# A change to a kernel

A Trainium2 kernel in Tile for eight cores. Each change is traced through the code before it is run; then its result is given, and at the end why.

## The inputs

From the reference program:

~~~python
kernel_name = 'mk_seq_postln_d2_jaxref_r4_ca66f6'
~~~

The reference program's inputs, by name, type and shape, before any split over the cores:

~~~text
L0_attn_x: bfloat16 [8, 1024, 256]
L0_attn_Wq: bfloat16 [256, 256]
L0_attn_bq: bfloat16 [256]
L0_attn_Wk: bfloat16 [256, 256]
L0_attn_bk: bfloat16 [256]
L0_attn_Wv: bfloat16 [256, 256]
L0_attn_bv: bfloat16 [256]
L0_attn_Wo: bfloat16 [256, 256]
L0_attn_bo: bfloat16 [256]
L0_ffn_controller: bfloat16 [256, 16, 4]
L0_ffn_f1: bfloat16 [256, 16, 4, 64]
L0_ffn_f2: bfloat16 [16, 4, 64, 256]
L0_ffn_bias: bfloat16 [16, 4, 64]
L1_attn_Wqkv: bfloat16 [768, 256]
L1_attn_Wproj: bfloat16 [256, 256]
L1_attn_bproj: bfloat16 [256]
L1_ffn_router_prob: bfloat16 [4, 512, 4]
L1_ffn_norm_w: bfloat16 [256]
L1_ffn_norm_b: bfloat16 [256]
L1_ffn_q_w: bfloat16 [256, 256]
L1_ffn_q_b: bfloat16 [256]
L1_ffn_k_w: bfloat16 [256, 256]
L1_ffn_k_b: bfloat16 [256]
L1_ffn_v_w: bfloat16 [256, 256]
L1_ffn_v_b: bfloat16 [256]
L1_ffn_o_w: bfloat16 [256, 256]
L1_ffn_o_b: bfloat16 [256]
~~~

## The kernel

This version passes the check below. Parts that the changes do not touch are left out, as marked.

~~~python
from contextlib import ExitStack
import numpy as np
import concourse.bass as bass
from concourse import mybir
F32 = mybir.dt.float32
F16 = mybir.dt.float16
BF16 = mybir.dt.bfloat16
I32 = mybir.dt.int32
F32R = mybir.dt.float32r
ACTF = mybir.ActivationFunctionType
ALU = mybir.AluOpType
AX = mybir.AxisListType
PSUM = bass.MemoryType.PSUM
GATHER = True
SAFE = False
MAN = {mybir.EngineType.PE}
DUP = 0
PEM = ()
WARM0 = 7
CHECK = True
FORCE = 0.0
PR1 = 1
JF2 = 0
JF1 = 0
DVM = (0,)
def input_shard_spec():
    return {"L0_attn_x": (("core_a", "core_b", "hbm"), None, None)}
def _tables():
    import ml_dtypes
    r = np.arange(32)
    f = 1.0 / 10000.0 ** ((r % 8) / 8.0)
    s = np.arange(1024)
# ... lines 33 to 35 left out
    rope = np.tile(rope, (4, 1)).astype(np.float32)
# ... lines 37 to 50 left out
    c16 = np.concatenate([ident, np.tile(early[:, None], (1, 4, 1)).reshape(128, 256)], 1).astype(np.float16)
    h2 = (p % 64 < 32).astype(np.float32)
    tie = np.tile(np.linspace(0.0, 1e-6, 16).astype(np.float32)[None], (128, 1))
# ... lines 54 to 57 left out
def kernel(tc, ins, outs):
# ... lines 59 to 64 left out
    V, S, G, T = nc.vector, nc.scalar, nc.gpsimd, nc.tensor
    SP = nc.sync
    with tc.tile_pool(name="const", bufs=1) as cp:
        x = cp.tile([128, 8, 256], BF16, name="x")
        xin = ins["L0_attn_x"][0].rearrange("(t p) d -> p t d", p=128)
        cb = cp.tile([128, 904], BF16, name="cb")
        raw = {}
        def load_w(name, ap_, eng):
            t = cp.tile([128, 2, 256], BF16, name="raw_" + name)
            eng.dma_start(t[:], ap_.rearrange("(c p) d -> p c d", p=128))
            raw[name] = t
        SP.dma_start(cb[:, 0:392], cb_d[:, 0:392])
# ... lines 77 to 81 left out
        rows = cp.tile([1, len(names), 256], BF16, name="rows")
        R = {}
        for i, n in enumerate(names):
            nc.gpsimd.dma_start(rows[0:1, i], ins[n][:].unsqueeze(0))
            R[n] = rows[0:1, i]
        cf = cp.tile([128, 534], F32, name="cf")
        SP.dma_start(cf[:, 0:22], cf_d[:, 0:22])
        rope = cp.tile([128, 1024], F32, name="rope")
        SP.dma_start(rope[:, 0:512], rope_d[:, 0:512])
        SP.dma_start(x[:, 4:8], xin[:, 4:8])
        c16t = cp.tile([128, 384], F16, name="c16t")
# ... lines 93 to 95 left out
        WT = {}
        def load_wT(name, ap_):
            r = ap_.shape[0]
            t = cp.tile([128, 2, r], BF16, name="T_" + name)
            for dc in range(2):
                SP.dma_start_transpose(out=t[:, dc], in_=ap_[:, dc * 128:(dc + 1) * 128])
            WT[name] = t
# ... lines 103 to 107 left out
        ctrl = cp.tile([128, 2, 2, 64], BF16, name="ctrl")
# ... lines 109 to 111 left out
        f1 = cp.tile([128, 2, 4096], BF16, name="f1")
        f1in = ins["L0_ffn_f1"].rearrange("(c p) n e f -> p c (n e f)", p=128)
        f2 = cp.tile([128, 32, 256], BF16, name="f2")
# ... lines 115 to 119 left out
        fb = cp.tile([32, 128], BF16, name="fb")
# ... lines 121 to 126 left out
        busy = cp.tile([128, 512], BF16, name="busy")
        V.memset(busy[:], 1.0)
        id16 = c16t[:, 0:128]
        cap = cp.tile([128, 256], BF16, name="cap")
        V.tensor_scalar(cap[:], cb[:, 392:648], -1.0, None, ALU.is_ge)
# ... lines 132 to 136 left out
        dupr = cp.tile([128, 128], F32R, name="dupr")
        V.tensor_copy(dupr[:], dup)
        ones = cp.tile([1, 512], BF16, name="ones")
        V.memset(ones[:], 1.0)
        ones32 = cp.tile([128, 32], BF16, name="ones32")
        V.memset(ones32[:], 1.0)
        shift0 = cp.tile([128, 1], F32, name="shift0")
        V.memset(shift0[:], 36.0)
        mh = cp.tile([128, 1], F32, name="mh")
# ... lines 146 to 148 left out
def _prep_and_run(env):
    class E:
        pass
    o = E()
    o.__dict__.update(env)
    o.prep = {}
    _body(o, SAFE, True)
    if CHECK:
        with o.tc.If(o.redo > 0):
            _body(o, True, False)
def _body(o, safe, first):
    tc, nc, ins, outs = o.tc, o.nc, o.ins, o.outs
    V, S, G, T, SP, cp = o.V, o.S, o.G, o.T, o.SP, o.cp
    R, WT, ident, id16, ones, bd, bd8 = o.R, o.WT, o.ident, o.id16, o.ones, o.bd, o.bd8
    x, rope, mh, prep = o.x, o.rope, o.mh, o.prep
    tag = "s" if safe else ""
    with (
        tc.tile_pool(name="act" + tag, bufs=1) as ap,
        tc.tile_pool(name="work" + tag, bufs=2) as wp,
        ExitStack() as es0,
        ExitStack() as es1,
        tc.tile_pool(name="ps_s" + tag, bufs=2, space=PSUM) as pss,
        tc.tile_pool(name="ps_m" + tag, bufs=2, space=PSUM) as psm,
    ):
        man = ExitStack()
        man.enter_context(tc.manual_schedule(engines=MAN))
        a0 = es0.enter_context(tc.tile_pool(name="act0" + tag, bufs=1))
        w0 = es0.enter_context(tc.tile_pool(name="work0" + tag, bufs=2))
        es00 = es0.enter_context(ExitStack())
        wa = es00.enter_context(tc.tile_pool(name="worka" + tag, bufs=2))
        def ps32(cols=512, tag="m"):
            return psm.tile([128, 512], F32, name=tag, tag=tag, bufs=2 if tag == "m" else 1)[:, 0:cols]
        def ps16(dt, tag="m"):
            return psm.tile([128, 1024], dt, name=tag, tag=tag, bufs=2 if tag == "m" else 1)
        def psS():
            return pss.tile([128, 2, 2, 256], F32, name="S", tag="S")
        def ps1S():
            return psS().rearrange("p a b q -> p a (b q)")[:, 0]
        def evac(out, in_, eng):
            if eng == "v":
                V.tensor_copy(out, in_)
            else:
                S.activation(out, in_, ACTF.Copy)
        def col(ps, row_ap):
            T.matmul(ps, lhsT=row_ap, rhs=ones[0:1, 0:1], start=True, stop=True)
        xT = a0.tile([128, 2, 1024], BF16, name="xT", tag="xT")
        def trans_tokens(dst, src, t0, n, idn, dt, eng, tag="m"):
            ps = ps16(dt, tag)
            pv = ps[:, 0:2 * n * 128].rearrange("p (d t e) -> p d t e", d=2, t=n)
            for i in range(n):
                for dc in range(2):
                    T.transpose(pv[:, dc, i], src[:, t0 + i, dc * 128:(dc + 1) * 128], idn)
            evac(dst[:, :, t0 * 128:(t0 + n) * 128].rearrange("p d (t e) -> p d t e", e=128), pv, eng)
        def transpose_perm(name):
            rw = o.raw[name]
            wt = cp.tile([128, 2, 16, 32], BF16, name="P_" + name)
            ps = ps16(BF16)
            pv = ps[:, 0:512].rearrange("p (d c e) -> p d c e", d=2, c=2)
            for dc in range(2):
                for c in range(2):
                    T.transpose(pv[:, dc, c], rw[:, c, dc * 128:(dc + 1) * 128], ident)
            src = ps[:, 0:512].rearrange("p (h i) -> p h i", i=16)
            dst = wt[:].rearrange("p d h i -> p (d h) i")
            V.tensor_copy(dst[:, :, 0:16], src)
            S.activation(dst[:, :, 16:24], src[:, :, 8:16], ACTF.Copy)
            S.activation(dst[:, :, 24:32], src[:, :, 0:8], ACTF.Copy)
            return wt
        def junk(ps, n):
            for _ in range(n):
                T.matmul(ps, lhsT=o.busy[:, 0:128], rhs=o.busy[:, 0:ps.shape[1]], start=True, stop=True)
        def warm(n):
            st = ps1S()
            for _ in range(n):
                T.matmul(st, lhsT=o.busy[:, 0:128], rhs=o.busy[:], start=True, stop=True)
        if first:
            warm(WARM0)
            prep["WkP"] = transpose_perm("Wk")
            bP = cp.tile([1, 2, 16, 32], BF16, name="bP")
            for i, n in enumerate(("L0_attn_bk", "L0_attn_bq")):
                bsrc = R[n].rearrange("a (h i) -> a h i", i=16)
                V.tensor_copy(bP[:, i, :, 0:16], bsrc)
                V.tensor_copy(bP[:, i, :, 16:24], bsrc[:, :, 8:16])
                V.tensor_copy(bP[:, i, :, 24:32], bsrc[:, :, 0:8])
        trans_tokens(xT, x, 0, 4, ident, BF16, "v")
        if first:
            prep["WqP"] = transpose_perm("Wq")
# ... lines 235 to 238 left out
            bqk = prep["bqk"] = cp.tile([128, 8], F32, name="bqk")
            V.tensor_copy(bqk[:], psb[:, 0:8])
        bqk, WkP, WqP = prep["bqk"], prep["WkP"], prep["WqP"]
        trans_tokens(xT, x, 4, 4, ident, BF16, "s")
        q_hat = a0.tile([128, 4, 1024], F32R, name="q_hat")
        k_hat = a0.tile([128, 4, 1024], F32R, name="k_hat")
        vaug = a0.tile([128, 8, 16, 17], F16, name="vaug")
        G.memset(vaug[:, :, :, 16:17], 1.0)
        kneg = a0.tile([128, 4], F32, name="kneg")
        xb = wa.tile([128, 8, 256], F32, name="xb", bufs=1)
        def proj_a(W, which, g, half, pool_path, ps):
# ... lines 250 to 253 left out
            ab = w0.tile([128, 512], F32R, name="ab", tag="ab", bufs=3)
            b = bqk[:, which * 4 + g:which * 4 + g + 1]
            if pool_path:
                qb = wa.tile([128, 512], F32, name="qb", bufs=2)
                S.activation(qb[:], ps, ACTF.Identity, bias=b)
                G.tensor_tensor(ab[:], qb[:], rope[:, sl], ALU.mult)
            else:
                V.scalar_tensor_tensor(ab[:], ps, b, rope[:, sl], ALU.add, ALU.mult)
            return sl, ab
        def proj_k(g, half, ps):
            sl, ab = proj_a(WkP, 0, g, half, False, ps)
            yield
            ps2 = ps32()
            T.matmul(ps2, lhsT=o.dupr[:], rhs=ab[:], start=True, stop=True)
            if half == 0 and safe:
                G.memset(kneg[:, g:g + 1], 0.0)
            elif half == 0:
                km = w0.tile([128, 1], F32, name="km", bufs=4)
                V.tensor_reduce(km[:], ps2, AX.X, ALU.max, apply_absolute_value=True)
                V.tensor_scalar(kneg[:, g:g + 1], km[:], o.nkeep, None, ALU.mult)
            S.activation(k_hat[:, g, sl], ps2, ACTF.Identity, bias=kneg[:, g:g + 1], scale=o.keep)
            yield
        def proj_q(g, half, ps):
            sl, ab = proj_a(WqP, 1, g, half, half == 0, ps)
            yield
            ps2 = ps32()
            T.matmul(ps2, lhsT=o.dupr[:], rhs=ab[:], start=True, stop=True)
            V.tensor_scalar(q_hat[:, g, sl], ps2, o.floor, None, ALU.max)
            if half == 0:
                V.tensor_tensor(q_hat[:, g, 0:64], q_hat[:, g, 0:64], o.early[:, g], ALU.mult)
            yield
        def project_v(t):
            ps = ps32(256)
            for dc in range(2):
                T.matmul(ps, lhsT=xT[:, dc, t * 128:(t + 1) * 128], rhs=WT["Wv"][:, dc, :], start=dc == 0, stop=dc == 1)
            evac(vaug[:, t, :, 0:16], ps.rearrange("p (h i) -> p h i", i=16), "s")
        def pipelined(jobs, lag):
            run = []
            for f in jobs:
                g = f()
                next(g)
                run.append(g)
                if len(run) > lag:
                    next(run.pop(0))
                yield
            for g in run:
                next(g)
            yield
        h0 = [ps1S, ps1S, lambda: ps32(tag="o"), lambda: ps32(tag="y")] * 2
        for _ in pipelined([(lambda g=g, f=f, i=i: f(g, 0, h0[2 * g + i]())) for g in range(4) for i, f in enumerate((proj_k, proj_q))], 2):
            pass
        def startup2():
            n = 0
            for _ in pipelined([(lambda g=g, f=f: f(g, 1, ps32(tag="o" if f is proj_k else "y"))) for g in range(4) for f in (proj_k, proj_q)], 2):
                if n % 2:
                    project_v(n // 2)
                yield
                n += 1
            for t in range(4, 8):
                project_v(t)
            if first:
# ... lines 315 to 317 left out
                bvc = cp.tile([128, 2], BF16, name="bvc")
                V.tensor_copy(bvc[:], psb2[:, 0:2])
                psr = ps32()
                for dc in range(2):
                    T.matmul(psr[0:1, 0:256], lhsT=bvc[:, dc:dc + 1], rhs=WT["Wo"][:, dc, :], start=dc == 0, stop=False)
                T.matmul(psr[0:1, 0:256], lhsT=ones[0:1, 0:1], rhs=R["L0_attn_bo"], start=False, stop=True)
                bo2 = prep["bo2"] = cp.tile([1, 256], F16, name="bo2")
                V.tensor_copy(bo2[:], psr[0:1, 0:256])
            psx = ps32(256)
            T.matmul(psx, lhsT=ones[0:1, 0:128], rhs=prep["bo2"][:], start=True, stop=True)
            for i in range(0, 8, 2):
                V.tensor_tensor(xb[:, i:i + 2], x[:, i:i + 2], psx.unsqueeze(1).to_broadcast([128, 2, 256]), ALU.add)
            yield
        def rsqrt_eps(out, var):
            t = wp.tile([128, 1], F32, name="lnv", bufs=4)
            G.tensor_scalar(t[:], var, 1e-5, None, ALU.add)
            G.tensor_tensor(out, t[:], mh[:], ALU.pow)
        def layernorm(pss_, outs_, eng="v", extras=None):
            n = len(pss_)
            st = wp.tile([128, n, 6], F32, name="st", tag="st%d" % n, bufs=3)
            mv = wp.tile([128, n, 2], F32, name="mv", tag="mv%d" % n, bufs=3)
            rs = wp.tile([128, n], F32, name="rs", tag="rs%d" % n, bufs=3)
            for i in range(n):
                V.bn_stats(st[:, i], pss_[i])
            for i in range(n):
                V.bn_aggr(mv[:, i], st[:, i])
            mhn = mh[:].to_broadcast([128, n])
            t = wp.tile([128, n], F32, name="lnv", tag="lnv%d" % n, bufs=3)
            V.tensor_scalar(t[:], mv[:, :, 1], 1e-5, None, ALU.add)
            G.tensor_tensor(rs[:], t[:], mhn, ALU.pow)
            if eng != "v":
                nb = wp.tile([128, n], F32, name="nb", tag="nb%d" % n, bufs=3)
                V.scalar_tensor_tensor(nb[:], mv[:, :, 0], -1.0, rs[:], ALU.mult, ALU.mult)
            for i in range(n):
                if eng == "v" or (eng == "b" and i % 2):
                    V.tensor_scalar(outs_[i], pss_[i], mv[:, i, 0:1], rs[:, i:i + 1], ALU.subtract, ALU.mult)
                else:
                    S.activation(outs_[i], pss_[i], ACTF.Identity, bias=nb[:, i:i + 1], scale=rs[:, i:i + 1])
            if extras is not None:
                v3 = wp.tile([128, 2, n], F32, name="v3", tag="v3%d" % n, bufs=3)
                V.tensor_tensor(v3[:, 0], rs[:], rs[:], ALU.mult)
                V.tensor_scalar(v3[:, 0], v3[:, 0], -1e-5, 1.0 + 1e-5, ALU.mult, ALU.add)
                G.tensor_tensor(v3[:, 1], v3[:, 0], mhn, ALU.pow)
                for i in range(n):
                    V.tensor_scalar(extras[i], outs_[i], v3[:, 1, i:i + 1], None, ALU.mult)
        x1 = a0.tile([128, 8, 256], F16, name="x1")
        Z0 = ap.tile([128, 8, 16], F32, name="Z0")
        zst = ap.tile([128, 2, 6], F32, name="zst")
        G.memset(zst[:], 1.0)
        def zstat(n, z):
            M = z.shape[0]
            V.tensor_reduce(zst[0:M, 0, n:n + 1], z, AX.XY if len(z.shape) > 2 else AX.X, ALU.max)
            V.tensor_reduce(zst[0:M, 1, n:n + 1], z, AX.XY if len(z.shape) > 2 else AX.X, ALU.min)
        recZ0 = ap.tile([128, 8, 16], F32, name="recZ0")
        Ptiles = {}
        nrow = wa.tile([128, 1024], BF16, name="nrow", bufs=1) if safe else None
        if safe:
            G.memset(nrow[:], 0.0)
        def row_max(i):
            k0 = max(i - 1, 0) * 128
            w = i * 128 + 128 - k0
            nm = wa.tile([128, 4, 4], F32, name="nm", bufs=2)
            for gp in range(2):
                for rp in range(2):
                    st = psS()
                    for ri in range(2):
                        T.matmul(st[:, ri, :, 0:w], lhsT=ident, rhs=o.mask2[:, :, 256 - w:256], start=True, stop=False)
                    for gi in range(2):
                        for ri in range(2):
                            r, g = 2 * rp + ri, 2 * gp + gi
                            T.matmul(st[:, ri, gi, 0:w], lhsT=q_hat[32 * r:32 * r + 32, g, i * 128:i * 128 + 128],
                                     rhs=k_hat[32 * r:32 * r + 32, g, k0:k0 + w], start=False, stop=gi == 1, tile_position=(32 * r, 0))
                    for ri in range(2):
                        V.tensor_reduce(nm[:, 2 * gp:2 * gp + 2, 2 * rp + ri], st[:, ri, :, 0:w], AX.X, ALU.max)
            nb = wa.tile([128, 16], BF16, name="nmb", bufs=2)
# ... lines 393 to 396 left out
        def scores(j):
            w = 256 if j < 7 else 128
            P = wa.tile([128, 2, 2, 2, 2, 256], BF16, name="P", bufs=3)
            Ptiles[j] = P
            yield from scores_(j, w, P)
# ... lines 402 to 433 left out
        def attn_out(i):
# ... lines 435 to 447 left out
            att = w0.tile([128, 16, 16], F16, name="att")
# ... lines 449 to 454 left out
            attT = wp.tile([128, 2, 128], F16, name="attT", bufs=2)
# ... lines 456 to 460 left out
            y = w0.tile([128, 256], F32, name="y0")
# ... lines 462 to 464 left out
        x2 = ap.tile([128, 8, 256], F16, name="x2")
        x2T = ap.tile([128, 2, 1024], F16, name="x2T")
        pTs, p32s = [], []
        x1Tt = []
        def router(half):
            if half == 0:
                x1Tt.append(a0.tile([128, 2, 1024], F16, name="x1T", tag="xT"))
                pTs.append(a0.tile([128, 1024], F16, name="pT"))
                p32s.append(a0.tile([128, 8, 128], F16, name="p32"))
# ... lines 474 to 481 left out
            L = w0.tile([128, 32, 16], F32, name="L", tag="ab", bufs=3)
            V.tensor_tensor(L[:], psl.rearrange("p (g t) -> p g t", t=16), o.tie.unsqueeze(1).to_broadcast([128, 32, 16]), ALU.add)
            mx = w0.tile([128, 32], F32, name="mx")
# ... lines 485 to 497 left out
        def pair(i):
            if i % 2 == 0:
                return [ps32(tag="o"), ps32(tag="y")]
            st = psS().rearrange("p a b q -> p a (b q)")
            return [st[:, 0], st[:, 1]]
# ... lines 503 to 515 left out
        def ffn(wf):
            pT = pTs[0]
            selT = wf.tile([128, 2, 64, 64], F16, name="selT", tag="big", bufs=2)
# ... lines 519 to 522 left out
            inner = wf.tile([128, 32, 64], F16, name="inner")
# ... lines 524 to 540 left out
            intT = wf.tile([128, 2, 64, 64], F16, name="intT", tag="big", bufs=2)
# ... lines 542 to 553 left out
            intN = wf.tile([128, 32, 256], F16, name="intN", tag="big", bufs=2)
            def ins_(c):
                pt = ps16(F16)
                for gq in range(4):
                    for dc in range(2):
                        gp = c * 4 + gq
                        T.transpose(pt[:, gq * 256 + dc * 128:gq * 256 + dc * 128 + 128],
                                    intT[:, dc, 2 * gp:2 * gp + 2].rearrange("p a e -> p (a e)"), id16)
                evac(intN[:, c * 4:c * 4 + 4].rearrange("p a b -> p (a b)"), pt[:], "v" if c % 2 == 0 else "s")
            def comb(t):
                py = ps32(tag="y" if t % 4 else "o").rearrange("p (t d) -> p t d", t=2)
                for k in range(2):
                    T.matmul(py[:, k], lhsT=ident, rhs=x1[:, t + k], start=k == 0, stop=False)
                for k in range(2):
                    for r in range(4):
                        T.matmul(py[32 * r:32 * r + 32, k], lhsT=pT[:, (t + k) * 128 + 32 * r:(t + k) * 128 + 32 * r + 32],
                                 rhs=intN[:, (t + k) * 4 + r], start=False, stop=k == 1, tile_position=(0, 32 * r))
                layernorm([py[:, 0], py[:, 1]], [x2[:, t], x2[:, t + 1]], "b")
            def x2t(t):
                trans_tokens(x2T, x2, t, 2, id16, F16, "v")
                l1_kv(t)
                l1_kv(t + 1)
            for f, i in ((ins_, 0), (ins_, 1), (ins_, 2), (comb, 0), (ins_, 3), (ins_, 4), (comb, 2), (ins_, 5), (x2t, 0), (ins_, 6), (comb, 4),
                         (ins_, 7), (x2t, 2), (comb, 6), (l1_q, 0), (x2t, 4), (x2t, 6), (l1_q, 1)):
                f(i)
            yield
        def segs(e):
            return [(0, 128), (1, 128)] if e == 0 else [(0, 256 >> e)]
        def prep1():
            psw = ps32()
            for i, n in enumerate(("L1_ffn_norm_w", "L1_ffn_norm_b")):
                for dc in range(2):
                    col(psw[:, i * 2 + dc:i * 2 + dc + 1], R[n][:, dc * 128:(dc + 1) * 128])
            wcol = cp.tile([128, 2], F32, name="wcol")
            V.tensor_copy(wcol[:], psw[:, 0:2])
            bm = cp.tile([128, 2, 4], BF16, name="bm")
# ... lines 590 to 593 left out
            for n in ("q_w", "k_w"):
                wd = prep[n] = cp.tile([128, 2, 8, 2, 32], F16, name="S_" + n)
# ... lines 596 to 598 left out
            wd = prep["v_w"] = cp.tile([128, 2, 256], F16, name="S_v_w")
            for dc in range(2):
                V.tensor_scalar(wd[:, dc], WT["v_w"][:, dc], wcol[:, dc:dc + 1], None, ALU.mult)
            yield
            psq = ps32()
            for i, n in enumerate(("q", "k")):
                for oc in range(2):
                    c = psq[:, i * 8 + oc * 4:i * 8 + oc * 4 + 4]
                    T.matmul(c, lhsT=R["L1_ffn_%s_b" % n][:, oc * 128:(oc + 1) * 128], rhs=ones[0:1, 0:4], start=True, stop=False)
                    for dc in range(2):
                        T.matmul(c, lhsT=WT[n + "_w"][:, dc, oc * 128:(oc + 1) * 128], rhs=bm[:, dc], start=False, stop=dc == 1)
            bcols = cp.tile([128, 2, 2, 4], F32, name="bcols")
            V.tensor_copy(bcols[:].rearrange("p a b c -> p (a b c)"), psq[:, 0:16])
            kc = cp.tile([128, 2, 4], F32, name="kc")
            V.tensor_tensor(kc[:], bcols[:, 1], bcols[:, 1, :, 0:1].to_broadcast([128, 2, 4]), ALU.subtract)
            psd = ps32()
            for i in range(2):
                T.matmul(psd[:, i * 8:i * 8 + 8], lhsT=o.dqm[:, 0, i], rhs=bcols[:, 0].rearrange("p a b -> p (a b)"), start=True, stop=True)
                T.matmul(psd[:, 16 + i * 8:24 + i * 8], lhsT=o.dqm[:, 1, i], rhs=kc[:].rearrange("p a b -> p (a b)"), start=True, stop=True)
            bqk2 = prep["bqk2"] = cp.tile([128, 2, 2, 2, 4], F32, name="bqk2")
            V.tensor_copy(bqk2[:].rearrange("p a b c d -> p (a b c d)"), psd[:, 0:32])
            yield
            vbr = prep["vbr"] = cp.tile([4, 256], F16, name="vbr")
            pv_ = ps32()
            T.matmul(pv_[0:4, 0:256], lhsT=ones[0:1, 0:4], rhs=R["L1_ffn_v_b"], start=True, stop=False)
            for dc in range(2):
                T.matmul(pv_[0:4, 0:256], lhsT=bm[:, dc], rhs=WT["v_w"][:, dc, :], start=False, stop=dc == 1)
            V.tensor_copy(vbr[:], pv_[0:4, 0:256])
            yield
        phiq = ap.tile([128, 2, 1024], F16, name="phiq")
        vv = ap.tile([128, 8, 2, 129], F16, name="vv")
        phik = ap.tile([128, 8, 256], F16, name="phik")
        G.memset(vv[:, :, :, 128:129], 1.0)
        def phi(out, ps, n):
            e = wp.tile([128, 512], F16, name="phie", bufs=3)
            S.activation(e[:, 0:n], ps, ACTF.Relu, scale=-1.0)
            S.activation(e[:, 0:n], e[:, 0:n], ACTF.Exp, scale=-1.0)
            V.scalar_tensor_tensor(out, ps, 0.0, e[:, 0:n], ALU.max, ALU.add)
        pkvs = []
        def l1_kv(t):
            ps = ps1S()
            for dc in range(2):
                T.matmul(ps, lhsT=x2T[:, dc, t * 128:(t + 1) * 128], rhs=WT["Wqkv"][:, dc, 256:768], start=dc == 0, stop=dc == 1)
            phi(phik[:, t], ps[:, 0:256], 256)
            evac(vv[:, t, :, 0:128], ps[:, 256:512].rearrange("p (c e) -> p c e", c=2), "v" if t % 2 else "s")
        def l1_sum():
            pkv = ps32(258, "o").rearrange("p (c e) -> p c e", c=2)
            for t in range(8):
                for cc in range(2):
                    T.matmul(pkv[:, cc], lhsT=phik[:, t, cc * 128:(cc + 1) * 128], rhs=vv[:, t, cc], start=t == 0 and cc == 0, stop=t == 7 and cc == 1)
            return pkv
        def l1_q(half):
            sl = slice(half * 512, half * 512 + 512)
            for cc in range(2):
                ps = ps32()
                for dc in range(2):
                    T.matmul(ps, lhsT=WT["Wqkv"][:, dc, cc * 128:(cc + 1) * 128], rhs=x2T[:, dc, sl], start=dc == 0, stop=dc == 1)
                phi(phiq[:, cc, sl], ps, 512)
        def adv(gen, n=1):
            for _ in range(n):
                next(gen, None)
        su, pr1 = startup2(), prep1()
        ro = router(0)
        if safe:
            adv(su, 99)
            for i in range(8):
                row_max(i)
        ao = [attn_out(i) for i in range(8)]
        for it in range(9):
            sc = scores(it) if it < 8 else iter(())
            for u in range(4):
                adv(sc)
                if it < 2:
                    adv(su, 2)
                if u == 0 and it >= 2:
                    adv(ao[it - 2])
                if u in (1, 2) and it >= 1:
                    adv(ao[it - 1])
                if u == 3 and it >= 2:
                    adv(ao[it - 2])
                if it >= 6 and u == 3:
                    adv(ro)
        adv(ao[7], 9)
        man.close()
        es00.close()
        with tc.tile_pool(name="workf" + tag, bufs=1, reuse_waits="tile") as wf:
            adv(router(1), 9)
            if first and PR1:
                adv(pr1, 9)
            ff = ffn(wf)
            adv(ff, 3)
            if first:
                adv(pr1, 9)
            adv(ff, 99)
        pkv = l1_sum()
        es0.close()
        a1 = es1.enter_context(tc.tile_pool(name="act1" + tag, bufs=1, reuse_waits="tile"))
        w1 = es1.enter_context(tc.tile_pool(name="work1" + tag, bufs=2, reuse_waits="tile"))
        kvb = a1.tile([128, 2, 136], F16, name="kvb")
# ... lines 698 to 700 left out
        x3 = a1.tile([128, 8, 256], F16, name="x3")
        xh = a1.tile([128, 8, 256], F16, name="xh")
        xhT = a1.tile([128, 2, 1024], F16, name="xhT")
        def l1_out():
            pd = ps32(128, "y").rearrange("p (t c e) -> p t c e", t=8, c=2)
            for t in range(8):
                for cc in range(2):
                    T.matmul(pd[:, t, cc], lhsT=phiq[:, cc, t * 128:(t + 1) * 128], rhs=kvb[:, cc, 128:136], start=True, stop=True)
            den = w1.tile([128, 8, 2, 8], F32, name="den", bufs=1)
            V.tensor_scalar(den[:], pd, 1e-6 / 1024.0, None, ALU.add)
            V.reciprocal(den[:], den[:])
            at = a1.tile([128, 8, 2, 8, 16], F16, name="at")
            attT = a1.tile([128, 8, 2, 128], F16, name="attT1")
            def s1(i):
                po = ps32().rearrange("p (t c e) -> p t c e", t=2, c=2)
                for k in range(2):
                    t = i + k
                    for cc in range(2):
                        T.matmul(po[:, k, cc], lhsT=phiq[:, cc, t * 128:(t + 1) * 128], rhs=kvb[:, cc, 0:128], start=True, stop=True)
                V.tensor_tensor(at[:, i:i + 2].rearrange("p t c h i -> p (t c h) i"), po.rearrange("p t c (h i) -> p (t c h) i", i=16),
                                den[:, i:i + 2].rearrange("p t c h -> p (t c h)").unsqueeze(2).to_broadcast([128, 32, 16]), ALU.mult)
            def s2(i):
                pt = ps16(F16, "o" if i % 4 else "y")[:, 0:512].rearrange("p (t d e) -> p t d e", t=2, d=2)
                for k in range(2):
                    af = at[:, i + k].rearrange("p c h i -> p (c h i)")
                    for dc in range(2):
                        T.transpose(pt[:, k, dc], af[:, dc * 128:(dc + 1) * 128], id16)
                evac(attT[:, i:i + 2], pt, "s")
            def s3(i):
                py = (psS()[:, 0] if i < 4 else ps32().rearrange("p (a q) -> p a q", a=2))
                for k in range(2):
                    t = i + k
                    T.matmul(py[:, k], lhsT=ident, rhs=x2[:, t], start=k == 0, stop=False)
                    T.matmul(py[:, k], lhsT=ones[0:1, 0:128], rhs=R["L1_attn_bproj"], start=False, stop=False)
                    for dc in range(2):
                        T.matmul(py[:, k], lhsT=attT[:, t, dc], rhs=WT["Wproj"][:, dc, :], start=False, stop=k == 1 and dc == 1)
                layernorm([py[:, 0], py[:, 1]], [x3[:, i], x3[:, i + 1]], "s", [xh[:, i], xh[:, i + 1]])
            def s4(i):
                trans_tokens(xhT, xh, i, 2, id16, F16, "s", "o" if i % 4 else "y")
            for f, i in ((s1, 0), (s1, 2), (s2, 0), (s1, 4), (s2, 2), (s3, 0), (s1, 6), (s2, 4), (s3, 2), (s2, 6), (s3, 4), (s3, 6),
                         (s4, 0), (s4, 2), (s4, 4), (s4, 6)):
                f(i)
        k2 = a1.tile([128, 4, 1024], F16, name="k2")
        q2 = a1.tile([128, 4, 1024], F16, name="q2")
        vf = a1.tile([128, 8, 256], F16, name="vf")
        kap = a1.tile([128, 4], F32, name="kap")
        kb = a1.tile([128, 4, 4], F32, name="kb")
        def qkv(e):
            sl = slice(e * 256, e * 256 + 256)
            sg = segs(e)
            def mm(ps, w, pr):
                for s, (dc, K) in enumerate(sg):
                    T.matmul(ps, lhsT=prep[w][0:K, dc, 2 * pr:2 * pr + 2].rearrange("p h d i -> p (h d i)"), rhs=xhT[0:K, dc, sl],
                             start=s == 0, stop=s == len(sg) - 1)
            for pr in range(4):
                oc, p = pr // 2, pr % 2
                ps = ps1S()[:, 0:256] if e == 0 and pr < 2 else ps32(256)
                mm(ps, "k_w", pr)
                if e == 0 and safe:
                    V.tensor_copy(kb[:, pr], prep["bqk2"][:, 1, p, oc])
                elif e == 0:
                    V.tensor_reduce(kap[:, pr:pr + 1], ps, AX.X, ALU.max, apply_absolute_value=True)
                    V.tensor_scalar(kap[:, pr:pr + 1], kap[:, pr:pr + 1], o.kf2, None, ALU.mult)
                    V.tensor_scalar(kb[:, pr], prep["bqk2"][:, 1, p, oc], kap[:, pr:pr + 1], None, ALU.add)
                if pr % 2:
                    V.tensor_scalar(k2[:, pr, sl], ps, o.keep2, kb[:, pr, e:e + 1], ALU.mult, ALU.add)
                else:
                    S.activation(k2[:, pr, sl], ps, ACTF.Identity, bias=kb[:, pr, e:e + 1], scale=o.keep2)
            for pr in range((4, 2, 1, 1)[e]):
                oc, p = pr // 2, pr % 2
                ps = ps32(256)
                mm(ps, "q_w", pr)
                V.tensor_scalar(q2[:, pr, sl], ps, prep["bqk2"][:, 0, p, oc, e:e + 1], o.floor2, ALU.add, ALU.max)
            for t in (2 * e, 2 * e + 1):
                ps = ps32(256)
                T.matmul(ps, lhsT=id16[0:4, e:e + 1].to_broadcast([4, 128]), rhs=prep["vbr"][:], start=True, stop=False)
                for s, (dc, K) in enumerate(sg):
                    T.matmul(ps, lhsT=xhT[0:K, dc, t * 128:(t + 1) * 128], rhs=prep["v_w"][0:K, dc, :], start=False, stop=s == len(sg) - 1)
                evac(vf[:, t], ps, "s" if t % 2 else "v")
        fin = a1.tile([128, 8, 256], BF16, name="fin")
        every = [a1.tile([128, 8, 512], BF16, name="every%d" % e) for e in range(4)] if GATHER else None
        flags = a1.tile([128, 8, 16], BF16, name="flags")
        flag = a1.tile([128, 16], BF16, name="flag")
        Z1 = a1.tile([128, 5, 256], F32, name="Z1")
        nrow1 = a1.tile([128, 1024], BF16, name="nrow1") if safe else None
        if safe:
            G.memset(nrow1[:], 0.0)
        def row_max1(t):
            e = t // 2
            nm = w1.tile([128, 8], F32, name="nm1")
            V.memset(nm[:], 0.0)
            for h in range(8 >> e):
                pr, ra = h // 2, h % 2
                st = psS().rearrange("p a b q -> p a (b q)")
                for half in range(2):
                    T.matmul(st[:, half], lhsT=q2[64 * ra:64 * ra + 64, pr, t * 128:t * 128 + 128],
                             rhs=k2[64 * ra:64 * ra + 64, pr, half * 512:half * 512 + 512], start=True, stop=True, tile_position=(64 * ra, 0))
                V.tensor_reduce(nm[:, h:h + 1], st, AX.XY, ALU.max)
            nb = w1.tile([128, 8], BF16, name="nmb1")
            V.tensor_scalar(nb[:], nm[:], -1.0, None, ALU.mult)
            ps = ps32(128)
            T.matmul(ps[0:8], lhsT=nb[:], rhs=ident, start=True, stop=True)
            V.tensor_copy(nrow1[0:8, t * 128:t * 128 + 128], ps[0:8])
        def unit(e, oc, kt0, pOZ):
            sl = slice(e * 256, e * 256 + 256)
            slots = []
            for p in range(2):
                for a in range(2):
                    if e < 2:
                        slots.append((a, p, 2 * p + a, 2 * oc + p, a, kt0))
                    elif e == 2:
                        slots.append((a, p, a, 0, a, kt0 + p))
                    else:
                        slots.append((a, p, 0, 0, 0, kt0 + 2 * p + a))
            st = psS()
            P = w1.tile([128, 2, 2, 256], BF16, name="P1", bufs=4)
            for a, p, r, pr, ra, kt in slots if safe else ():
                h = 2 * pr + ra
                T.matmul(st[:, a, p], lhsT=ident[:, h:h + 1].to_broadcast([128, 128]), rhs=nrow1[:, sl], start=p == 0, stop=False)
            for a, p, r, pr, ra, kt in slots:
                T.matmul(st[:, a, p], lhsT=k2[64 * ra:64 * ra + 64, pr, kt * 128:(kt + 1) * 128],
                         rhs=q2[64 * ra:64 * ra + 64, pr, sl], start=p == 0 and not safe, stop=p == 1, tile_position=(64 * ra, 0))
            S.activation(P[:], st[:], ACTF.Exp, scale=1.0 / 16.0)
            for z in range(2):
                for a, p, r, pr, ra, kt in slots:
                    T.matmul(pOZ[32 * r:32 * r + 32, z], lhsT=o.ones32[:] if z else vf[:, kt, oc * 128 + 32 * r:oc * 128 + 32 * r + 32],
                             rhs=P[:, a, p], start=kt == 0 and z == 0, stop=kt == 7 and z == 1, tile_position=(0, 32 * r))
        aT = a1.tile([128, 5, 256], F16, name="aT")
        def norm(e, oc, pOZ):
            M = (128, 128, 64, 32)[e]
            i = oc if e == 0 else e + 1
            V.tensor_scalar(Z1[0:M, i], pOZ[0:M, 1], 1e-30, None, ALU.max)
            rz = w1.tile([128, 256], F32, name="rz")
            V.reciprocal(rz[0:M], Z1[0:M, i])
            V.tensor_tensor(aT[0:M, i], pOZ[0:M, 0], rz[0:M], ALU.mult)
        def final(e):
            m = 256 >> e
            M = min(m, 128)
            py = ps32().rearrange("p (t d) -> p t d", t=2)
            for k in range(2):
                T.matmul(py[:, k], lhsT=ident, rhs=x3[:, 2 * e + k], start=k == 0, stop=False)
                T.matmul(py[:, k], lhsT=ident, rhs=x3[:, 2 * e + k], start=False, stop=False)
                T.matmul(py[:, k, 0:m], lhsT=ones[0:1, 0:128], rhs=R["L1_ffn_o_b"][:, 0:m], start=False, stop=False)
            for k in range(2):
                n = 2 if e == 0 else 1
                for oc in range(n):
                    T.matmul(py[:, k, 0:m], lhsT=aT[0:M, oc if e == 0 else e + 1, k * 128:k * 128 + 128], rhs=WT["o_w"][0:M, oc, 0:m],
                             start=False, stop=oc == n - 1 and k == 1)
            layernorm([py[:, 0], py[:, 1]], [fin[:, 2 * e], fin[:, 2 * e + 1]], "b" if e == 3 else "v")
            oo = outs[0].rearrange("b (e t p) d -> e p b t d", t=2, p=128)[e]
            if GATHER:
                cc = cst[0]
                cc.remote_dma_broadcast_einops(every[e][:], fin[:, 2 * e:2 * e + 2].rearrange("p t d -> p (t d)"), remote_sem=cc.sems[e],
                                               repeat="R p f -> S p R f")
                cc.wait_inc(cc.sems[e], 16, acquire=[every[e][:]])
                for b in range(8):
                    SP.dma_start(oo[:, b], every[e][:, b].rearrange("p (t d) -> p t d", t=2))
            else:
                SP.dma_start(oo[:, 0], fin[:, 2 * e:2 * e + 2])
        def newOZ(tag):
            return ps32(tag=tag).rearrange("p (z q) -> p z q", z=2)
        l1_out()
        cst = []
        esc = ExitStack()
        if GATHER:
            cst.append(esc.enter_context(tc.collective(replica_groups=[list(range(8))], shared_outs=[t[:] for t in every] + [flags[:]], sems=5)))
        qkv(0)
        if safe:
            for e in range(1, 4):
                qkv(e)
            for t in range(8):
                row_max1(t)
        pO = [newOZ("o"), newOZ("y")]
        for e in range(4):
            if e < 3 and not safe:
                qkv(e + 1)
            for oc in range(2):
                for kt in (2 * e, 2 * e + 1):
                    unit(0, oc, kt, pO[oc])
        for oc in range(2):
            norm(0, oc, pO[oc])
        for e in range(1, 4):
            pO = newOZ("o" if e % 2 else "y")
            for kt in range(0, 8, (1, 1, 2, 4)[e]):
                unit(e, 0, kt, pO)
                if kt == 2 and e == 1:
                    final(0)
                if kt == 4 and e == 2:
                    final(1)
            norm(e, 0, pO)
        final(2)
        final(3)
        if not safe and CHECK:
            for e in range(4):
                for i in ((0, 1) if e == 0 else (e + 1,)):
                    zstat(1 + i, Z1[0:(128, 128, 64, 32)[e], i])
            zstat(0, Z0[:])
            zz = a1.tile([128, 4], F32, name="zz")
            V.reduce_max(zz[:, 0:1], zst[:, 0], axis=AX.X)
            V.tensor_reduce(zz[:, 1:2], zst[:, 1], AX.X, ALU.min)
            V.tensor_scalar(zz[:, 2:3], zz[:, 0:1], 1e35, None, ALU.is_le)
            V.tensor_scalar(zz[:, 3:4], zz[:, 1:2], 1e-29, zz[:, 2:3], ALU.is_ge, ALU.mult)
            V.tensor_scalar(flag[:], zz[:, 3:4].to_broadcast([128, 16]), -1.0, 1.0 + FORCE, ALU.mult, ALU.add)
            if GATHER:
                cc = cst[0]
# ... lines 906 to 910 left out
            psf = ps32(1)
            T.matmul(psf[0:1], lhsT=flag[:, 0:1], rhs=o.busy[:, 0:1], start=True, stop=True)
            redo = cp.tile([1, 1], I32, name="redo")
            V.tensor_copy(redo[:], psf[0:1])
        esc.close()
    if not safe and CHECK:
        o.redo = nc.values_load(redo[0:1, 0:1], min_val=0, max_val=256)
~~~

## The check

Each version is built for the chip and then run in the instruction-level simulator with its race detector on. The run must end, and the outputs must be finite and agree with the reference within bounds. A version can fail by a data race, a semaphore race, a deadlock, NaN or inf, wrong values, a read of memory that it has not written, or a refusal by the build. The simulator fills memory that was never written with NaN and refuses most reads of bytes that still belong to an earlier tile. Tile gives a tile its slot at its first write; tiles of one tag take their slots in the order in which the code first writes them, while other ready work may be reordered; a deadlock over slots is found when the kernel is built. The race detector takes semaphore waits and drains, with what follows from them, as order. Queue order serves between TensorE's matmuls and transposes, except in the row-tile case below; on another engine it does not order a compute instruction's write after an earlier compute instruction's read, whatever the distance. It also counts as data races, when nothing orders them, two engines on one PSUM bank and 32-partition quadrant, reads included; two matmuls from different row tiles of one tiling mode into one bank and quadrant; and two Pool instructions in which different Q7 cores both read or both write the same 16 partitions, the cores being counted from each operand's start partition. A wait on an engine's compute instruction covers its earlier compute instructions. Most reads of SBUF or PSUM bytes last written under another tensor's name are refused, padding included.

## Change 1, to the kernel above

~~~diff
--- before.py
+++ after.py
@@ -20,6 +20,10 @@
 CHECK = True
 FORCE = 0.0
 PR1 = 1
+MAN2 = {mybir.EngineType.PE}
+FIN = (20, 27, 30)
+J4 = (0, 0, 0, 0)
+PB = 3
 JF2 = 0
 JF1 = 0
 DVM = (0,)
@@ -192,8 +196,12 @@
         def col(ps, row_ap):
             T.matmul(ps, lhsT=row_ap, rhs=ones[0:1, 0:1], start=True, stop=True)
         xT = a0.tile([128, 2, 1024], BF16, name="xT", tag="xT")
-        def trans_tokens(dst, src, t0, n, idn, dt, eng, tag="m"):
+        def junk(ps, n):
+            for _ in range(n):
+                T.matmul(ps, lhsT=o.busy[:, 0:128], rhs=o.busy[:, 0:ps.shape[1]], start=True, stop=True)
+        def trans_tokens(dst, src, t0, n, idn, dt, eng, tag="m", jk=0):
             ps = ps16(dt, tag)
+            junk(ps[:].bitcast(F32), jk)
             pv = ps[:, 0:2 * n * 128].rearrange("p (d t e) -> p d t e", d=2, t=n)
             for i in range(n):
                 for dc in range(2):
@@ -213,9 +221,6 @@
             S.activation(dst[:, :, 16:24], src[:, :, 8:16], ACTF.Copy)
             S.activation(dst[:, :, 24:32], src[:, :, 0:8], ACTF.Copy)
             return wt
-        def junk(ps, n):
-            for _ in range(n):
-                T.matmul(ps, lhsT=o.busy[:, 0:128], rhs=o.busy[:, 0:ps.shape[1]], start=True, stop=True)
         def warm(n):
             st = ps1S()
             for _ in range(n):
@@ -736,7 +741,7 @@
                         T.matmul(py[:, k], lhsT=attT[:, t, dc], rhs=WT["Wproj"][:, dc, :], start=False, stop=k == 1 and dc == 1)
                 layernorm([py[:, 0], py[:, 1]], [x3[:, i], x3[:, i + 1]], "s", [xh[:, i], xh[:, i + 1]])
             def s4(i):
-                trans_tokens(xhT, xh, i, 2, id16, F16, "s", "o" if i % 4 else "y")
+                trans_tokens(xhT, xh, i, 2, id16, F16, "s", "o" if i % 4 else "y", J4[i // 2])
             for f, i in ((s1, 0), (s1, 2), (s2, 0), (s1, 4), (s2, 2), (s3, 0), (s1, 6), (s2, 4), (s3, 2), (s2, 6), (s3, 4), (s3, 6),
                          (s4, 0), (s4, 2), (s4, 4), (s4, 6)):
                 f(i)
@@ -766,17 +771,20 @@
                     V.tensor_scalar(k2[:, pr, sl], ps, o.keep2, kb[:, pr, e:e + 1], ALU.mult, ALU.add)
                 else:
                     S.activation(k2[:, pr, sl], ps, ACTF.Identity, bias=kb[:, pr, e:e + 1], scale=o.keep2)
+                yield
             for pr in range((4, 2, 1, 1)[e]):
                 oc, p = pr // 2, pr % 2
                 ps = ps32(256)
                 mm(ps, "q_w", pr)
                 V.tensor_scalar(q2[:, pr, sl], ps, prep["bqk2"][:, 0, p, oc, e:e + 1], o.floor2, ALU.add, ALU.max)
+                yield
             for t in (2 * e, 2 * e + 1):
                 ps = ps32(256)
                 T.matmul(ps, lhsT=id16[0:4, e:e + 1].to_broadcast([4, 128]), rhs=prep["vbr"][:], start=True, stop=False)
                 for s, (dc, K) in enumerate(sg):
                     T.matmul(ps, lhsT=xhT[0:K, dc, t * 128:(t + 1) * 128], rhs=prep["v_w"][0:K, dc, :], start=False, stop=s == len(sg) - 1)
                 evac(vf[:, t], ps, "s" if t % 2 else "v")
+                yield
         fin = a1.tile([128, 8, 256], BF16, name="fin")
         every = [a1.tile([128, 8, 512], BF16, name="every%d" % e) for e in range(4)] if GATHER else None
         flags = a1.tile([128, 8, 16], BF16, name="flags")
@@ -801,6 +809,7 @@
             ps = ps32(128)
             T.matmul(ps[0:8], lhsT=nb[:], rhs=ident, start=True, stop=True)
             V.tensor_copy(nrow1[0:8, t * 128:t * 128 + 128], ps[0:8])
+        sums = {}
         def unit(e, oc, kt0, pOZ):
             sl = slice(e * 256, e * 256 + 256)
             slots = []
@@ -813,7 +822,7 @@
                     else:
                         slots.append((a, p, 0, 0, 0, kt0 + 2 * p + a))
             st = psS()
-            P = w1.tile([128, 2, 2, 256], BF16, name="P1", bufs=4)
+            P = w1.tile([128, 2, 2, 256], BF16, name="P1", bufs=PB)
             for a, p, r, pr, ra, kt in slots if safe else ():
                 h = 2 * pr + ra
                 T.matmul(st[:, a, p], lhsT=ident[:, h:h + 1].to_broadcast([128, 128]), rhs=nrow1[:, sl], start=p == 0, stop=False)
@@ -821,10 +830,23 @@
                 T.matmul(st[:, a, p], lhsT=k2[64 * ra:64 * ra + 64, pr, kt * 128:(kt + 1) * 128],
                          rhs=q2[64 * ra:64 * ra + 64, pr, sl], start=p == 0 and not safe, stop=p == 1, tile_position=(64 * ra, 0))
             S.activation(P[:], st[:], ACTF.Exp, scale=1.0 / 16.0)
-            for z in range(2):
-                for a, p, r, pr, ra, kt in slots:
-                    T.matmul(pOZ[32 * r:32 * r + 32, z], lhsT=o.ones32[:] if z else vf[:, kt, oc * 128 + 32 * r:oc * 128 + 32 * r + 32],
-                             rhs=P[:, a, p], start=kt == 0 and z == 0, stop=kt == 7 and z == 1, tile_position=(0, 32 * r))
+            yield
+            for a, p, r, pr, ra, kt in slots:
+                T.matmul(pOZ[32 * r:32 * r + 32, 0], lhsT=vf[:, kt, oc * 128 + 32 * r:oc * 128 + 32 * r + 32],
+                         rhs=P[:, a, p], start=kt == 0, stop=False, tile_position=(0, 32 * r))
+            z = sums.setdefault((e, oc), [])
+            n = (8, 8, 4, 2)[e]
+            u = z[-1][1] + 1 if z else 0
+            z.append((P, u, 1))
+            while e < 3 and len(z) > 1 and z[-1][2] == z[-2][2] and z[-1][2] < (4 if u < 4 else 2):
+                (A, _, k), (B, _, _) = z[-2:]
+                V.tensor_tensor(A[:], A[:], B[:], ALU.add)
+                z[-2:] = [(A, u, 2 * k)]
+            if u == n - 1:
+                for i, (A, _, _) in enumerate(z):
+                    for a, p, r, pr, ra, kt in slots:
+                        T.matmul(pOZ[32 * r:32 * r + 32, 1], lhsT=o.ones32[:], rhs=A[:, a, p], start=False, stop=i == len(z) - 1 and (e < 2 or p == 1 and (e == 2 or a == 1)),
+                                 tile_position=(0, 32 * r))
         aT = a1.tile([128, 5, 256], F16, name="aT")
         def norm(e, oc, pOZ):
             M = (128, 128, 64, 32)[e]
@@ -864,31 +886,42 @@
         esc = ExitStack()
         if GATHER:
             cst.append(esc.enter_context(tc.collective(replica_groups=[list(range(8))], shared_outs=[t[:] for t in every] + [flags[:]], sems=5)))
-        qkv(0)
+        for _ in qkv(0):
+            pass
         if safe:
             for e in range(1, 4):
-                qkv(e)
+                for _ in qkv(e):
+                    pass
             for t in range(8):
                 row_max1(t)
-        pO = [newOZ("o"), newOZ("y")]
-        for e in range(4):
-            if e < 3 and not safe:
-                qkv(e + 1)
-            for oc in range(2):
-                for kt in (2 * e, 2 * e + 1):
-                    unit(0, oc, kt, pO[oc])
-        for oc in range(2):
-            norm(0, oc, pO[oc])
-        for e in range(1, 4):
-            pO = newOZ("o" if e % 2 else "y")
-            for kt in range(0, 8, (1, 1, 2, 4)[e]):
-                unit(e, 0, kt, pO)
-                if kt == 2 and e == 1:
-                    final(0)
-                if kt == 4 and e == 2:
-                    final(1)
-            norm(e, 0, pO)
-        final(2)
+        man2 = esc.enter_context(tc.manual_schedule(engines=MAN2))
+        pO = {(0, 0): newOZ("o"), (0, 1): newOZ("y")}
+        units = [(0, oc, kt) for e in range(4) for oc in range(2) for kt in (2 * e, 2 * e + 1)]
+        units += [(e, 0, kt) for e in range(1, 4) for kt in range(0, 8, (1, 1, 2, 4)[e])]
+        last = {(e, oc): max(i for i, u in enumerate(units) if u[:2] == (e, oc)) for e, oc in [(0, 0), (0, 1), (1, 0), (2, 0), (3, 0)]}
+        prev = None
+        qg = iter(())
+        for i, u in enumerate(units + [None]):
+            if i < 16 and i % 4 == 0:
+                adv(qg, 99)
+                qg = qkv(i // 4 + 1) if i < 12 and not safe else iter(())
+            g = None
+            if u is not None:
+                e, oc, kt = u
+                if (e, oc) not in pO:
+                    pO[e, oc] = newOZ("moy"[e - 1])
+                g = unit(e, oc, kt, pO[e, oc])
+                next(g)
+            adv(qg, 2)
+            if prev is not None:
+                adv(prev, 2)
+                for k, j in last.items():
+                    if j == i - 1:
+                        norm(*k, pO[k])
+            prev = g
+            for e, j in enumerate(FIN):
+                if i == j:
+                    final(e)
         final(3)
         if not safe and CHECK:
             for e in range(4):
~~~

### Trace

1. The diff in order.
 - Constants: MAN2 = {PE}, FIN = (20, 27, 30), J4 all zeros, PB = 3.
 - `junk` moves above `trans_tokens`. That helper gains `jk` and a call on `ps[:].bitcast(F32)`, touching tags m, o and y.
 - `s4` passes `J4[i // 2]`.
 - `qkv` becomes a generator with a `yield` after each k, q and v item.
 - `unit` becomes a generator. Its P1 tag goes from 4 to PB = 3 buffers, and a dict `sums` keeps P tiles per (e, oc).
 - The ones-matmuls into `pOZ[..., 1]` move to the last unit of a group, and VectorE adds P tiles together in between.
 - The driver becomes a list of 30 units run one unit ahead, under manual PE scheduling. The OZ tiles of e = 1, 2, 3 take tags m, o, y.

2. Junk hunk. `J4` is (0, 0, 0, 0) and the default `jk` is 0, so `for _ in range(n)` emits nothing. The view is 1024 two-byte elements recast as 512 fp32, one 2 KiB bank. `junk` is defined before its first call. No instruction changes here.

3. `qkv` coverage. Is every k2, q2 and vf block written before a unit reads it? `qkv(0)` is drained before the loop. At i = 0, 4, 8 the generators for e = 1, 2, 3 start, and at i = 4, 8, 12 `adv(qg, 99)` drains the previous one. Units 4 to 7 use kt = 2, 3, which are columns 256 to 511, written by `qkv(1)` and drained at i = 4. Units 12 to 15 use kt = 6, 7, drained at i = 12. The writers precede the readers in the code.

4. PSUM accumulation in `pOZ`. Now only z = 0 carries `start=kt == 0`, and the ones-matmuls all have `start=False`. For e = 0, kt = 0 the four slots have r = 0..3, so each starts once in its own quadrant. The Trainium skill's PSUM page says such a start clears the written bits of the whole 2 KiB bank on that quadrant. The z = 1 columns, 256 to 511 of the same bank, are therefore clear, and the first ones-matmul overwrites them while later ones add. For e = 2, kt0 = 0, slots p = 0 have kt = 0 and slots p = 1 have kt = 1, so each quadrant starts once. For e = 3 only kt = 0 starts. The sums are sound in that respect.

5. FIN indices. There are 16 + 8 + 4 + 2 = 30 units, so the loop ends with i = 30 and u = None. `norm` for (0, 0) comes at i = 14, since its last unit is index 13; for (0, 1) it comes at i = 16, before `final(0)` at 20. `norm(1, 0)` comes at i = 24, before `final(1)` at 27. `norm(2, 0)` comes at 28 and `norm(3, 0)` at 30, ahead of `final(2)` and `final(3)`. The writer of each `aT` block precedes its reader.

6. Lifetimes in P1, the item that shrank. The deciding lines are `P = w1.tile([128, 2, 2, 256], BF16, name="P1", bufs=PB)` and `z.append((P, u, 1))`, with the loop condition `z[-1][2] == z[-2][2] and z[-1][2] < (4 if u < 4 else 2)`. When two entries merge, the older tile A survives and B has its last use. Survivors are read by the ones-matmuls only at `u == n - 1`, so they stay live until then.

7. The unit order for e = 0 is (oc 0: kt 0, 1), (oc 1: kt 0, 1), (oc 0: kt 2, 3), (oc 1: kt 2, 3), and so on. Call the tiles a0, a1, b0, b1, a2, a3, b2, b3. The second half of unit i − 1 is issued after the first half of unit i.
 - i = 0: Exp writes a0. One slot held.
 - i = 1: Exp writes a1. Second half of unit 0: z(0,0) = [a0 ×1]. Held: a0, a1.
 - i = 2: Exp writes b0. Held: a0, a1, b0, all three slots. Second half of unit 1: values matmul from a1, then a0 += a1, giving z(0,0) = [a0 ×2]. a1 is finished.
 - i = 3: Exp writes b1 in the slot of a1. Held: a0, b0, b1. Second half of unit 2: z(0,1) = [b0 ×1].

8. Does unit 4 already lock? Its Exp needs a slot for a2 while a0, b0 and b1 hold all three. b1 is released by the second half of unit 3: the values matmul on PE and the add b0 += b1 on VectorE. On PE this follows only the score matmuls of unit 4, which need an S slot (two buffers) and not a P1 slot; the S slot of unit 2 is freed by its Exp. Nothing in the second half of unit 3 depends on a2, so that wait is met. The cost there is a stall, not a cycle.

9. Unit 5. After step 8 the holders are a0 (×2, group 0), b0 (×2, group 1) and a2. The second half of unit 4 has u = 2, so z(0,0) = [a0 ×2, a2 ×1]. The counts 2 and 1 differ, the `while` does not run, and a2 stays live. The Exp of unit 5 must now write a3. Which of the three can be released first?
 - a0: its next use is the merge after a2 + a3, and its last use is the ones-matmul at u = 7 of group 0 (unit 13).
 - b0: its last use is at u = 7 of group 1 (unit 15).
 - a2: its last uses are `V.tensor_tensor(A[:], A[:], B[:], ALU.add)` with A = a2, B = a3, and then a0 += a2. Both come in the second half of unit 5 and need a3.
 Every holder waits on an instruction that depends on a3 or on a still later P1 tile, and a3 waits for a holder to be released.

10. Could reordering or another slot help? First writes of one tag keep code order, so a3 cannot be passed over by b2; a later tile would need the same slots anyway. Moving VectorE or ScalarE work early cannot help either, since the add that frees a2 reads a3. No other line uses tag P1, and `bufs=PB` is exactly 3. The demand at this point is four tiles at once: a0, b0, a2, a3. The cycle exists on every schedule, and since the order is static, slot allocation at build time must meet it.

11. Remaining places, briefly. The VectorE add has bf16 SBUF operands, both starting at partition 0, which is legal. The OZ tile of e = 1 on tag m leaves one m bank for `final(0)`, which needs one at a time. SBUF use shrinks by one P1 buffer. `proj_a`, `scores_` and other partly hidden code does not touch P1 as far as the printed lines show.

12. Weighing. The fault in step 9 is certain: group sums for oc = 0 and oc = 1 pin two P1 slots, the lone third tile of group 0 pins the last, and its partner cannot be written. It arises while slots are assigned, before any run could show values or races. Nothing examined earlier in the diff points to a refusal for another reason. The forecast is a deadlock over the P1 slots, reported when the kernel is built.

Verdict before the run: it deadlocks (chance of passing: 3 in 100).

### Result

The version deadlocked.

~~~text
concourse.bass_interp.DeadlockException: Deadlock detected!
Tile P1_2369 (needed by I-2374, InstActivation from kernel.py::832) is waiting for a slot of tag 'P1' (without tag= or offset=, a tile's tag is its name) of pool 'work1' (bufs=3); all of that tag's slots are held by P1_2284, P1_2314, P1_2351.
If the tiles on a line above must be live at the same time, raise bufs= for their tag or give some of them another tag.
Core 0, ins I-2391, InstActivation from kernel.py::832 deadlocked waiting for instruction I-2374, InstActivation from kernel.py::832 to start in instruction I-2391
Core 0, ins I-2399, InstMatmult from kernel.py::835 deadlocked waiting for instruction I-2374, InstActivation from kernel.py::832 to complete in instruction I-2399
Core 0, ins I-2400, InstMatmult from kernel.py::835 deadlocked waiting for instruction I-2374, InstActivation from kernel.py::832 to complete in instruction I-2400
Core 0, ins I-2400, InstMatmult from kernel.py::835 deadlocked waiting for instruction I-2399, InstMatmult from kernel.py::835 to start in instruction I-2400
Core 0, ins I-2401, InstMatmult from kernel.py::835 deadlocked waiting for instruction I-2399, InstMatmult from kernel.py::835 to start in instruction I-2401
Core 0, ins I-2402, InstMatmult from kernel.py::835 deadlocked waiting for instruction I-2399, Ins
~~~

## Trying a fix

Step 9 found it: P1_2369 is a3, wanted by Exp I-2374; P1_2284, P1_2314 and P1_2351 are a0, b0 and a2. Later sums would pin more, up to six slots at unit 13. Finished sums need earlier ones-matmuls, and unit 5 needs a fourth buffer.

~~~diff
--- before.py
+++ after.py
@@ -24,5 +24,5 @@
 FIN = (20, 27, 30)
 J4 = (0, 0, 0, 0)
-PB = 3
+PB = 4
 JF2 = 0
 JF1 = 0
@@ -837,5 +837,5 @@
             z = sums.setdefault((e, oc), [])
             n = (8, 8, 4, 2)[e]
-            u = z[-1][1] + 1 if z else 0
+            u = kt0 * n // 8
             z.append((P, u, 1))
             while e < 3 and len(z) > 1 and z[-1][2] == z[-2][2] and z[-1][2] < (4 if u < 4 else 2):
@@ -843,9 +843,10 @@
                 V.tensor_tensor(A[:], A[:], B[:], ALU.add)
                 z[-2:] = [(A, u, 2 * k)]
-            if u == n - 1:
+            if u == n - 1 or z[-1][2] == (4 if u < 4 else 2):
                 for i, (A, _, _) in enumerate(z):
                     for a, p, r, pr, ra, kt in slots:
-                        T.matmul(pOZ[32 * r:32 * r + 32, 1], lhsT=o.ones32[:], rhs=A[:, a, p], start=False, stop=i == len(z) - 1 and (e < 2 or p == 1 and (e == 2 or a == 1)),
+                        T.matmul(pOZ[32 * r:32 * r + 32, 1], lhsT=o.ones32[:], rhs=A[:, a, p], start=False, stop=u == n - 1 and i == len(z) - 1 and (e < 2 or p == 1 and (e == 2 or a == 1)),
                                  tile_position=(0, 32 * r))
+                z.clear()
         aT = a1.tile([128, 5, 256], F16, name="aT")
         def norm(e, oc, pOZ):
~~~

Sums leave after u = 3, 5 and 7, and unit 5 needs exactly four tiles: a0, b0, a2, a3. Unit 6 may wait for unit 5's second half, which needs no later P1 tile. Four buffers match the passing kernel's space. Same sums and matmul count, with stop only at the end. The remaining risk is a fault in manual PE order or PSUM slots that the build never reached. Chance of passing: 83 in 100.

The patched version passed the check.

The run confirms that four P1 buffers suffice once finished sums leave early; the patched version was not run on a chip. It cures the deadlock. It gives up the fourth buffer that the change had saved and the gathering of all ones-matmuls in a group's last unit, and Exp of unit 6 may wait for the second half of unit 5. `PB = 4` and the early clearing were not tested apart.

## Why change 1 failed

The rule is in the message: tiles that must be live together need that many `bufs`, or some of them another tag. The kernel before change 1 held each P only for its own unit's matmuls, so no slot waited for a later unit's tile. The build stops while ordering, so no program exists that a chip could run.

The trace in hindsight. Step 9 decided it, and the message shows exactly three holders and a waiting activation.

Step 8 has false words: it says of unit 3's second half "On PE this follows only the score matmuls of unit 4". `adv(qg, 2)` stands between them, so two `qkv(2)` steps of matmuls precede it as well. They need no P1 slot, so the conclusion that unit 4 only stalls stands.

The recounts of units, `FIN` indices, drains and merges agree. The first result settles the doubt whether reordering could rescue unit 5, but says nothing of PSUM accumulation or `norm` order. The patched version ran and passed with the changed unit order, `norm` order and `FIN` as they were, and with the ones-matmuls still carrying `start=False`, which bears out steps 4 and 5. No deciding step rested on left-out lines.

To carry over. When a change defers the last read of rotating tiles, as with pairwise sums over two interleaved groups, count at each new write the survivors of every open group, any unpaired tile and the new tile, and compare with `bufs`. Leave out a tile whose remaining uses wait in no way for the new tile or a later one of that tag, as b1 at unit 4: it costs a wait, not a deadlock.
